# A change to a kernel

A Trainium2 kernel in Tile for eight cores. Each change is traced through the code before it is run; then its result is given, and at the end why.

## The inputs

From the reference program:

~~~python
kernel_name = 'mk_conv_seq_d4_conv_nchw512_2cd87b'
~~~

The reference program's inputs, by name, type and shape, before any split over the cores:

~~~text
x: bfloat16 [4, 512, 32, 32]
L0_conv_Wp: bfloat16 [1536, 512]
L0_conv_bp: bfloat16 [1536]
L0_conv_Wo: bfloat16 [512, 512]
L0_conv_bo: bfloat16 [512]
L1_conv_wq: bfloat16 [64, 512]
L1_conv_bq: bfloat16 [64]
L1_conv_wk: bfloat16 [64, 512]
L1_conv_bk: bfloat16 [64]
L1_conv_wv: bfloat16 [512, 512]
L1_conv_bv: bfloat16 [512]
L1_conv_gamma: bfloat16 [1]
L2_conv_norm_w: bfloat16 [512]
L2_conv_w_qkv: bfloat16 [1536, 512]
L2_conv_b_qkv: bfloat16 [1536]
L2_conv_w_proj: bfloat16 [512, 512]
L2_conv_b_proj: bfloat16 [512]
L3_conv_norm_w: bfloat16 [512]
L3_conv_norm_b: bfloat16 [512]
L3_conv_qkv_w: bfloat16 [1536, 512]
L3_conv_qkv_b: bfloat16 [1536]
L3_conv_proj_w: bfloat16 [512, 512]
L3_conv_proj_b: bfloat16 [512]
~~~

## The kernel

This version passes the check below. Parts that the changes do not touch are left out, as marked.

~~~python
import math
from concourse import bass, mybir
from concourse.masks import make_identity
from concourse.replica_groups import get_cc_xor_peer_info
F32 = mybir.dt.float32
BF = mybir.dt.bfloat16
AF = mybir.ActivationFunctionType
ALU = mybir.AluOpType
AX = mybir.AxisListType
POOL = mybir.EngineType.Pool
SP = mybir.EngineType.SP
NARM = 512
ds = bass.ds
def input_shard_spec():
    return {}
def _bits(m):
    return bin(m).count("1")
def kernel(tc, ins, outs):
    nc = tc.nc
    pid = nc.partition_id()
    par = pid % 2
    oth = 1 - par
    bat = pid // 2
    V, S, G, T = nc.vector, nc.scalar, nc.gpsimd, nc.tensor
    mm = T.matmul
    def vec1(name):
        return ins[name][:]
    with (
# ... lines 29 to 33 left out
    ):
        S.preload_act_table_set("natural_log_exp_and_others")
        rs_r = cp.tile([128, 2, 512], BF, name="rs_r")
        sx_r = cp.tile([128, 8], F32, name="sx_r")
        kx_r = cp.tile([128, 4, 64], BF, name="kx_r")
        sk_r = cp.tile([64, 1], F32, name="sk_r")
        AB = cp.tile([128, 10, 8, 64], BF, name="AB")
        xc_r = cp.tile([128, 4, 512], BF, name="xc_r")
        rk_r = cp.tile([128, 8], F32, name="rk_r")
        u_r = cp.tile([128, 4, 512], BF, name="u_r")
        x3_r = cp.tile([128, 4, 512], BF, name="x3_r")
        sta_r = cp.tile([128, 4, 6], F32, name="sta_r")
        r3_r = cp.tile([128, 4, 2, 128], BF, name="r3_r")
        fin = nc.dram_tensor("fin", (4, 7, 128, 4, 128), BF, kind="Internal")
        shared = [t[:] for t in (rs_r, sx_r, kx_r, sk_r, AB, xc_r, rk_r, u_r, x3_r, sta_r, r3_r)]
        shared += [fin[:, :, :, :, :]]
        with tc.collective(replica_groups=[list(range(8))], shared_outs=shared, sems=56) as cc:
            sem_i = [0]
            def next_sem():
                sem_i[0] += 1
                return cc.sems[sem_i[0] - 1]
            def pair_send(pairs):
                sem = next_sem()
                for arm in tc.SwitchCoreId([POOL], n=NARM):
                    pi = get_cc_xor_peer_info(arm.logical, 1, node_id_4=arm.node_id_4)
                    for d, s in pairs:
                        cc.remote_dma(d, s, remote_sem=sem, pid=pi.peer_pid,
                                      routing_id=pi.peer_routing_id, dma_engine_mask=pi.peer_dma_mask)
                cc.wait_inc(sem, 16 * len(pairs), acquire=[d for d, _ in pairs])
            xr = ins["x"][:, :, :, :].rearrange("b (t p) h w -> p b t (h w)", p=128)
            x_own = cp.tile([128, 4, 512], BF, name="x_own")
            x_oth = cp.tile([128, 4, 512], BF, name="x_oth")
            wn0 = cp.tile([128, 6, 512], BF, name="wn0", tag="wn")
# ... lines 67 to 70 left out
            vq = cp.tile([2, 128], BF, name="vq")
# ... lines 72 to 75 left out
            ident = cp.tile([128, 128], BF, name="ident")
            make_identity(nc, ident[:])
            ones_c = cp.tile([128, 128], BF, name="ones_c")
            V.memset(ones_c[:], 1.0 / 512)
            ones_b = cp.tile([128, 128], BF, name="ones_b")
            V.memset(ones_b[:], 1.0)
            gmat = cp.tile([128, 128], F32, name="gmat")
            G.memset(gmat[:], 1.0 / 16)
            G.affine_select(out=gmat[:], in_=gmat[:], compare_op=ALU.is_ge, fill=0.0, base=0,
                            pattern=[[-16, 8], [0, 16]], channel_multiplier=1)
            G.affine_select(out=gmat[:], in_=gmat[:], compare_op=ALU.is_ge, fill=0.0, base=15,
                            pattern=[[16, 8], [0, 16]], channel_multiplier=-1)
            warm = psP.tile([128, 512], F32, name="pp")
            for _ in range(36):
                mm(warm[:, 0:128], lhsT=ones_b[:], rhs=ones_b[:], start=True, stop=True)
            vt = cp.tile([64, 128], BF, name="vt")
            V.memset(vt[:], 0.0)
            V_BO, V_BV0, V_BQ1, V_W2, V_BQ2, V_BV2, V_BP2, V_W3, V_B3, V_BQ3, V_BV3, V_BP3 = (
                0, 4, 8, 9, 13, 17, 21, 25, 29, 33, 35, 39)
            def vrow(r0, src, n):
                ld(out=vt[r0:r0 + n, :], in_=src)
            def rows(name):
                return vec1(name).rearrange("(a p) -> a p", p=128)
            def load_nat(name, tag):
                t = cp.tile([128, 4, 512], BF, name=tag, tag="nat", bufs=2)
                ld(out=t[:], in_=ins[name][:, :].rearrange("(i p) c -> p i c", p=128))
                return t
            def load_colperm(name, tag):
                t = cp.tile([128, 4, 512], BF, name=tag, tag="nat", bufs=2)
                src = ins[name][:, :].rearrange("(i p) c -> p i c", p=128)
                ld(out=t[:, :, 0:256], in_=src[:, :, ds(par * 256, 256)])
                ld(out=t[:, :, 256:512], in_=src[:, :, ds(oth * 256, 256)])
                return t
# ... lines 109 to 120 left out
            vrow(V_BQ3, b3[ds(par * 2, 2), :], 2)
            vrow(V_BV3, b3[ds(8 + par * 2, 2), :], 2)
            vrow(V_BV3 + 2, b3[ds(8 + oth * 2, 2), :], 2)
            vrow(V_BP3, rows("L3_conv_proj_b"), 4)
            w2q = cp.tile([128, 4, 512], BF, name="w2q")
            w2v = cp.tile([128, 4, 512], BF, name="w2v")
            w2ks = cp.tile([128, 4, 64], BF, name="w2ks")
            wps = cp.tile([64, 512], BF, name="wps")
            wbs = cp.tile([128, 64], BF, name="wbs")
# ... lines 130 to 136 left out
            wqkn = cp.tile([128, 512], BF, name="wqkn")
            ld(out=wqkn[0:64, :], in_=ins["L1_conv_wq"][:, :])
            ld(out=wqkn[64:128, :], in_=ins["L1_conv_wk"][:, :])
            bkr = cp.tile([1, 64], BF, name="bkr")
            ld(out=bkr[:], in_=vec1("L1_conv_bk").rearrange("(a p) -> a p", a=1))
            wvn = load_nat("L1_conv_wv", "wvn")
            bv1 = cp.tile([64, 512], BF, name="bv1")
            ld(out=bv1[:], in_=vec1("L1_conv_bv").partition_broadcast(64))
            gam = cp.tile([128, 1], BF, name="gam")
            ld(out=gam[:], in_=vec1("L1_conv_gamma").partition_broadcast(128))
            w3n = cp.tile([128, 6, 512], BF, name="w3n", tag="wn")
            w3src = ins["L3_conv_qkv_w"][:, :].rearrange("(t g i p) c -> p t g i c", t=3, g=2, p=128)
            for t in range(3):
                ld(out=w3n[:, 2 * t:2 * t + 2, :], in_=w3src[:, t, ds(par, 1), :, :])
            wp3n = load_colperm("L3_conv_proj_w", "wp3n")
            def bank(shape, dt=F32, pool=psM):
                return pool.tile(shape, dt, name="mm" if pool is psM else "pp")
            def transpose4(src_blocks, pool=psM):
                pt = bank([128, 4, 128], BF, pool)
                for i, s in enumerate(src_blocks):
                    T.transpose(pt[:, i, :], s, ident[:])
                return pt
            wT0 = cp.tile([128, 4, 3, 4, 64], BF, name="wT0", tag="wT")
            qT = [cp.tile([128, 2, 512], BF, name=f"qT{j}", tag=f"q{j}") for j in range(2)]
            kT = [cp.tile([128, 2, 512], BF, name=f"kT{j}", tag=f"k{j}") for j in range(2)]
            v_sb = cp.tile([128, 8, 4, 65], BF, name="v_sb", tag="v")
            V.memset(v_sb[:, :, :, 64:65], 1.0)
            vec = cp.tile([128, 64], F32, name="vec")
            vecb = cp.tile([128, 64], BF, name="vecb")
            vqc = cp.tile([128, 2], F32, name="vqc")
            xh = [x_own, x_oth]
            def wt0_tile(i):
                pt = transpose4([wn0[:, i, b * 128:(b + 1) * 128] for b in range(4)], psP if i > 2 else psM)
                for s in range(2):
                    h, t = divmod(2 * i + s, 3)
                    V.tensor_copy(wT0[:, :, t, h, :], pt[:, :, s * 64:(s + 1) * 64])
            def l0_qk(j, t, half):
                ps = bank([128, 512])
                for b in range(4):
                    mm(ps[:], lhsT=wT0[:, b, t, 2 * j:2 * j + 2, :], rhs=xh[half][:, b, :], start=b == 0, stop=b == 3)
                if t == 0:
                    V.tensor_scalar_add(qT[j][:, half, :], ps[:], vqc[:, j:j + 1])
                else:
                    V.tensor_copy(kT[j][:, half, :], ps[:])
            def l0_v(nt):
                ps = bank([128, 256])
                half, o = divmod(nt, 4)
                for b in range(4):
                    mm(ps[:], lhsT=xh[half][:, b, o * 128:(o + 1) * 128], rhs=wT0[:, b, 2, :, :], start=b == 0, stop=b == 3)
                V.tensor_copy(v_sb[:, nt, :, 0:64], ps[:].rearrange("p (h d) -> p h d", h=4))
# ... lines 187 to 191 left out
            den0 = cp.tile([128, 8, 4], F32, name="den0")
            rs_s = cp.tile([128, 2, 512], BF, name="rs_s", tag="rs")
            rs_o = cp.tile([128, 2, 512], BF, name="rs_o", tag="ro")
            def l0_scores(j, half):
                pT = wp.tile([128, 8, 2, 512], BF, name="pT", bufs=3)
                for kt in range(8):
                    s = psS.tile([128, 2, 512], F32, name="s")
                    kh, ko = divmod(kt, 4)
                    for h in range(2):
                        hs = slice(h * 64, (h + 1) * 64)
                        mm(s[:, h, :], lhsT=kT[j][hs, kh, ko * 128:(ko + 1) * 128], rhs=qT[j][hs, half, :], start=True, stop=True)
                    S.activation(pT[:, kt, :, :], s[:], AF.Exp, scale=0.125)
                return pT
            def l0_av(j, half, pT):
                rq = wp.tile([128, 4, 128], BF, name="rq")
                for h in range(2):
                    av = bank([128, 4, 65])
                    for qt in range(4):
                        for kt in range(8):
                            mm(av[:, qt, :], lhsT=pT[:, kt, h, qt * 128:(qt + 1) * 128], rhs=v_sb[:, kt, 2 * j + h, :],
                               start=kt == 0, stop=kt == 7)
                    k = (j * 2 + half) * 2 + h
                    V.tensor_copy(den0[:, k, :], av[:, :, 64])
                    rec = wp.tile([128, 4], F32, name="rec")
                    V.reciprocal(rec[:], den0[:, k, :])
                    V.tensor_tensor(rq[:, :, h * 64:(h + 1) * 64], av[:, :, 0:64],
                                    rec[:].unsqueeze(2).to_broadcast([128, 4, 64]), op=ALU.mult)
                pt = transpose4([rq[:, qt, :] for qt in range(4)])
                dst = rs_s if half else rs_o
                V.tensor_copy(dst[:, j, :], pt[:].rearrange("p a b -> p (a b)"))
                if half:
                    pair_send([(rs_r[:, j, :], rs_s[:, j, :])])
# ... lines 224 to 245 left out
            ab = cp.tile([128, 10, 64], BF, name="ab")
            G.memset(ab[:, 8:10, :], 0.0)
            wpsT = cp.tile([128, 4, 64], BF, name="wpsT")
# ... lines 249 to 267 left out
            cc.remote_dma_broadcast_einops(AB[:], ab[:],
                                           remote_sem=sem, repeat="R p t f -> S p t R f")
            cc.wait_inc(sem, 16, acquire=[AB[:]])
            l0_av(1, 1, p11)
            woT = cp.tile([128, 4, 512], BF, name="woT")
            wqkT = cp.tile([128, 4, 128], BF, name="wqkT")
            wvT = cp.tile([128, 4, 512], BF, name="wvT")
            w3T = cp.tile([128, 4, 6, 128], BF, name="w3T", tag="wT")
            wp3T = cp.tile([128, 4, 512], BF, name="wp3T")
            def prep_T(dst, nat, cpy):
                for i in range(4):
                    pt = transpose4([nat[:, i, b * 128:(b + 1) * 128] for b in range(4)], psP)
                    cpy(dst[:, :, i * 128:(i + 1) * 128], pt[:])
            prep_T(woT, won, V.tensor_copy)
            pbo = bank([128, 4], F32, psP)
# ... lines 283 to 286 left out
            bo = cp.tile([128, 4], F32, name="bo")
# ... lines 288 to 292 left out
            x1 = cp.tile([128, 4, 512], BF, name="x1", tag="x1")
            sx = cp.tile([128, 8], F32, name="sx")
            chunks = [(0, rs_o[:, 0, :]), (2, rs_r[:, 0, :]), (3, rs_r[:, 1, :]), (1, rs_o[:, 1, :])]
            for ct in range(4):
                ps = bank([128, 512])
                for n, (w, r) in enumerate(chunks):
                    mm(ps[:], lhsT=woT[:, w, ct * 128:(ct + 1) * 128], rhs=r, start=n == 0, stop=n == 3)
                V.scalar_tensor_tensor(x1[:, ct, :], ps[:], bo[:, ct:ct + 1], x_own[:, ct, :], op0=ALU.add, op1=ALU.add,
                                       accum_out=sx[:, ct:ct + 1])
            kf = cp.tile([128, 4, 64], BF, name="kf")
            psk_ = bank([128, 4, 64])
            for nt in range(4):
                for b in range(4):
                    mm(psk_[:, nt, :], lhsT=x1[:, b, nt * 128:(nt + 1) * 128], rhs=wqkT[:, b, 64:128], start=b == 0, stop=False)
                mm(psk_[:, nt, :], lhsT=ones_b[0:1, :], rhs=bkr[:], start=False, stop=True)
            spk = cp.tile([128, 512], F32, name="spk", tag="rb")[:, 0:256]
            pskf = psk_[:].rearrange("p a b -> p (a b)")
            V.tensor_scalar_min(spk, pskf, 40.0)
            S.activation(spk, spk, AF.Exp)
            S.activation(spk, spk, AF.Ln, bias=1.0)
            V.tensor_tensor(kf[:].rearrange("p a b -> p (a b)"), spk, pskf, op=ALU.max)
            xT = cp.tile([128, 4, 512], BF, name="xT", tag="sq")
            for nt in range(4):
                pt = transpose4([x1[:, b, nt * 128:(nt + 1) * 128] for b in range(4)], psP if nt % 2 else psM)
                S.copy(xT[:, nt, :], pt[:].rearrange("p a b -> p (a b)"))
            psk = bank([128, 4, 64])
            for ct in range(4):
                for nt in range(4):
                    mm(psk[:, ct, :], lhsT=xT[:, nt, ct * 128:(ct + 1) * 128], rhs=kf[:, nt, :], start=nt == 0, stop=nt == 3)
            kfx = cp.tile([128, 4, 64], BF, name="kfx")
# ... lines 323 to 326 left out
            sk = cp.tile([64, 1], F32, name="sk")
            V.tensor_copy(sk[:], pss[:])
            pair_send([(kx_r[:], kfx[:]), (sk_r[:], sk[:])])
            bq1 = vec[0:64, V_BQ1:V_BQ1 + 1]
            qf = cp.tile([64, 512], F32, name="qf")
            qfb = cp.tile([64, 512], BF, name="qfb")
            psq = psS.tile([128, 2, 512], F32, name="s")
            for b in range(4):
                mm(psq[0:64, 0, :], lhsT=wqkT[:, b, 0:64], rhs=x1[:, b, :], start=b == 0, stop=b == 3)
            qe = wp.tile([128, 512], F32, name="tt", bufs=3)[0:64]
            ql = wp.tile([128, 512], F32, name="tt", bufs=3)[0:64]
            qt_ = wp.tile([128, 512], F32, name="tt", bufs=3)[0:64]
            V.tensor_scalar(qe, psq[0:64, 0, :], bq1, 40.0, op0=ALU.add, op1=ALU.min)
            S.activation(qe, qe, AF.Exp)
            S.activation(ql, qe, AF.Ln, bias=1.0)
            G.tensor_scalar(qt_, qe, -0.5, 1.0, op0=ALU.mult, op1=ALU.add)
            G.tensor_tensor(qt_, qt_, qe, op=ALU.mult)
            V.tensor_tensor(ql, ql, qt_, op=ALU.max)
            V.scalar_tensor_tensor(qf[:], psq[0:64, 0, :], bq1, ql, op0=ALU.add, op1=ALU.max)
            V.tensor_copy(qfb[:], qf[:])
            mx1 = cp.tile([128, 2, 4, 512], BF, name="mx1", tag="p2x")[:, 0]
            V.tensor_tensor(mx1[:, :, 0:256], x1[:, :, 0:256], x1[:, :, 256:512], op=ALU.max)
            V.tensor_tensor(mx1[:, :, 0:128], mx1[:, :, 0:128], mx1[:, :, 128:256], op=ALU.max)
            V.tensor_reduce(sx[:, 4:8], mx1[:, :, 0:128], axis=AX.X, op=ALU.max)
            pair_send([(sx_r[:], sx[:])])
            skf = cp.tile([64, 1], F32, name="skf")
            V.tensor_tensor(skf[:], sk[:], sk_r[:], op=ALU.add)
            skb = cp.tile([64, 64], BF, name="skb")
# ... lines 355 to 361 left out
            kv = cp.tile([64, 512], BF, name="kv")
            V.scalar_tensor_tensor(kv[:], bv1[:], skf[:], pkv[:], op0=ALU.mult, op1=ALU.add)
            rn = cp.tile([128, 512], F32, name="rn", tag="rb")[0:64]
            S.activation(rn, psd[:], AF.Ln)
            S.activation(rn, rn, AF.Exp, scale=-1.0)
            qn = cp.tile([64, 512], BF, name="qn")
            V.tensor_tensor(qn[:], qf[:], rn, op=ALU.mult)
            gt = cp.tile([128, 12], F32, name="gt")
# ... lines 370 to 372 left out
            gg = cp.tile([128, 4], F32, name="gg")
            V.tensor_scalar_mul(gg[:], gt[:, 8:12], gam[:])
            x2 = cp.tile([128, 4, 512], BF, name="x2")
            for ct in range(4):
                ps = bank([128, 512])
                mm(ps[:], lhsT=kv[:, ct * 128:(ct + 1) * 128], rhs=qn[:], start=True, stop=True)
                V.scalar_tensor_tensor(x2[:, ct, :], ps[:], gg[:, ct:ct + 1], x1[:, ct, :], op0=ALU.mult, op1=ALU.add)
            prep_T(wp3T, wp3n, V.tensor_copy)
            for i in range(6):
                pt = transpose4([w3n[:, i, b * 128:(b + 1) * 128] for b in range(4)], psP)
                V.tensor_copy(w3T[:, :, i, :], pt[:])
            pbp = bank([128, 4], F32, psP)
            for m in range(4):
                for d in range(4):
                    mm(pbp[:, m:m + 1], lhsT=wp3T[:, d, m * 128:(m + 1) * 128], rhs=vecb[:, V_BV3 + d:V_BV3 + 1 + d], start=d == 0, stop=d == 3)
            pb = cp.tile([128, 4], F32, name="pb")
            V.tensor_tensor(pb[:], pbp[:], vec[:, V_BP3:V_BP3 + 4], op=ALU.add)
            xc = cp.tile([128, 4, 512], BF, name="xc")
            sq = cp.tile([128, 4, 512], BF, name="sq", tag="sq")
# ... lines 392 to 402 left out
            kb = cp.tile([128, 4], BF, name="kb")
            ob = cp.tile([128, 4], F32, name="ob")
# ... lines 405 to 410 left out
            eps2 = cp.tile([128, 1], F32, name="eps2")
            V.memset(eps2[:], 1e-5)
            rb = cp.tile([128, 512], F32, name="rb", tag="rb")
            S.activation(rb[:], psb[:], AF.Ln, bias=eps2[:])
            S.activation(rb[:], rb[:], AF.Exp, scale=-0.5)
            g = cp.tile([128, 4, 512], BF, name="g", tag="x1")
# ... lines 417 to 428 left out
            rt = cp.tile([128, 4], F32, name="rt")
            S.activation(rt[:], pst[:, 0:4], AF.Ln, bias=eps2[:])
            S.activation(rt[:], rt[:], AF.Exp, scale=-0.5)
            rk = cp.tile([128, 8], F32, name="rk")
# ... lines 433 to 435 left out
            u_o = cp.tile([128, 4, 512], BF, name="u_o")
# ... lines 437 to 442 left out
            p2 = cp.tile([128, 8, 512], BF, name="p2", tag="p2")
            pa = cp.tile([128, 4, 512], BF, name="pa", tag="sq")
            for kt in range(8):
                kx_, rk_, o = (xc, rk, kt) if kt < 4 else (xc_r, rk_r, kt - 4)
                s = psS.tile([128, 2, 512], F32, name="s")
                for m in range(4):
                    mm(s[:, 0, :], lhsT=kx_[:, m, o * 128:(o + 1) * 128], rhs=g[:, m, :], start=m == 0, stop=m == 3)
                S.activation(p2[:, kt, :], s[:, 0, :], AF.Exp, scale=rk_[:, o:o + 1], bias=rk_[:, 4 + o:5 + o])
                if kt % 2:
                    V.tensor_tensor(pa[:, kt // 2, :], p2[:, kt - 1, :], p2[:, kt, :], op=ALU.add)
                if kt % 4 == 3:
                    k = kt // 2
                    V.tensor_tensor(pa[:, k - 1, :], pa[:, k - 1, :], pa[:, k, :], op=ALU.add)
            psd = bank([128, 512])
            mm(psd[:], lhsT=ones_b[:], rhs=pa[:, 0, :], start=True, stop=False)
            mm(psd[:], lhsT=ones_b[:], rhs=pa[:, 2, :], start=False, stop=True)
            rden = cp.tile([128, 512], F32, name="rden", tag="rb")
            S.activation(rden[:], psd[:], AF.Ln)
            S.activation(rden[:], rden[:], AF.Exp, scale=-1.0)
            x3 = cp.tile([128, 4, 512], BF, name="x3")
            sta = cp.tile([128, 4, 2, 6], F32, name="sta")
            sta_o = cp.tile([128, 4, 6], F32, name="sta_o")
            xn = cp.tile([128, 2, 4, 512], BF, name="xn", tag="p2x")
            mv = cp.tile([128, 4, 2], F32, name="mv")
            def l2_out(o):
                ps = bank([128, 512])
                for kt in range(8):
                    ut, k = (u_o, kt) if kt < 4 else (u_r, kt - 4)
                    mm(ps[:], lhsT=ut[:, k, o * 128:(o + 1) * 128], rhs=p2[:, kt, :], start=kt == 0, stop=kt == 7)
                tt = wp.tile([128, 512], F32, name="tt", bufs=3)
                V.tensor_tensor(tt[:], ps[:], rden[:], op=ALU.mult)
                V.scalar_tensor_tensor(x3[:, o, :], tt[:], ob[:, o:o + 1], x2[:, o, :], op0=ALU.add, op1=ALU.add)
                V.bn_stats(sta_o[:, o, :], x3[:, o, :])
            def l3_norm(q):
                os = slice(2 * q, 2 * q + 2)
                V.tensor_copy(sta[:, os, 0, :], sta_o[:, os, :])
                V.tensor_copy(sta[:, os, 1, :], sta_r[:, os, :])
                ge = wp.tile([128, 2, 2], F32, name="ge")
                for o in (2 * q, 2 * q + 1):
                    V.bn_aggr(mv[:, o, :], sta[:, o, :, :])
                V.tensor_copy(ge[:, 0, :], mv[:, os, 0])
                V.tensor_tensor(ge[:, 1, :], mv[:, os, 0], mv[:, os, 0], op=ALU.mult)
                V.tensor_tensor(ge[:, 1, :], ge[:, 1, :], mv[:, os, 1], op=ALU.add)
                psg = psS.tile([128, 2, 512], F32, name="s")[:, 0, 0:4]
                mm(psg, lhsT=gmat[:], rhs=ge[:].rearrange("p a b -> p (a b)"), start=True, stop=True)
                gs = wp.tile([128, 2, 2], F32, name="gs")
                V.tensor_copy(gs[:].rearrange("p a b -> p (a b)"), psg)
                gv = wp.tile([128, 2], F32, name="gv")
                V.tensor_tensor(gv[:], gs[:, 0, :], gs[:, 0, :], op=ALU.mult)
                V.tensor_tensor(gv[:], gs[:, 1, :], gv[:], op=ALU.subtract)
                S.activation(gv[:], gv[:], AF.Ln, bias=eps2[:])
                S.activation(gv[:], gv[:], AF.Exp, scale=-0.5)
                ga = wp.tile([128, 2, 2], F32, name="ga")
                V.tensor_tensor(ga[:, 0, :], gv[:], vec[:, V_W3 + 2 * q:V_W3 + 2 * q + 2], op=ALU.mult)
                V.tensor_tensor(ga[:, 1, :], gs[:, 0, :], ga[:, 0, :], op=ALU.mult)
                V.tensor_tensor(ga[:, 1, :], vec[:, V_B3 + 2 * q:V_B3 + 2 * q + 2], ga[:, 1, :], op=ALU.subtract)
                for k in range(2):
                    b = 2 * q + k
                    V.tensor_scalar(xn[:, 0, b, :], x3[:, b, :], ga[:, 0, k:k + 1], ga[:, 1, k:k + 1], op0=ALU.mult, op1=ALU.add)
                    S.activation(xn[:, 1, b, :], x3_r[:, b, :], AF.Identity, scale=ga[:, 0, k:k + 1], bias=ga[:, 1, k:k + 1])
            for q in range(2):
                for o in (2 * q, 2 * q + 1):
                    l2_out(o)
                os = slice(2 * q, 2 * q + 2)
                pair_send([(sta_r[:, os, :], sta_o[:, os, :]), (x3_r[:, os, :], x3[:, os, :])])
                l3_norm(q)
            q3 = [cp.tile([128, 2, 512], BF, name=f"q3{h}", tag=f"q{h}") for h in range(2)]
            k3 = [cp.tile([128, 2, 512], BF, name=f"k3{h}", tag=f"k{h}") for h in range(2)]
            v3 = cp.tile([128, 8, 2, 129], BF, name="v3", tag="v")
            V.memset(v3[:, :, :, 128:129], 1.0)
            def l3_qk(h, t):
                ps = psS.tile([128, 2, 512], F32, name="s")
                for half in range(2):
                    for b in range(4):
                        mm(ps[:, half, :], lhsT=w3T[:, b, 2 * t + h, :], rhs=xn[:, half, b, :], start=b == 0, stop=b == 3)
                if t == 0:
                    V.tensor_scalar_add(q3[h][:], ps[:], vec[:, V_BQ3 + h:V_BQ3 + 1 + h])
                else:
                    V.tensor_copy(k3[h][:], ps[:])
            def l3_v(nt):
                half, o = divmod(nt, 4)
                ps = bank([128, 2, 128])
                for b in range(4):
                    mm(ps[:], lhsT=xn[:, half, b, o * 128:(o + 1) * 128], rhs=w3T[:, b, 4:6, :], start=b == 0, stop=b == 3)
                V.tensor_copy(v3[:, nt, :, 0:128], ps[:])
            den3 = cp.tile([128, 8, 2], F32, name="den3")
            r3_s = cp.tile([128, 4, 2, 128], BF, name="r3_s", tag="rs")
            r3_o = cp.tile([128, 4, 2, 128], BF, name="r3_o", tag="ro")
            fo = cp.tile([128, 4, 4, 128], BF, name="fo", tag="x1")
            sc3 = 1.0 / math.sqrt(128.0)
            out = outs[0][:, :, :, :].rearrange("b (t p) h w -> p b t (h w)", p=128)
            def l3_scores(c):
                pT = wp.tile([128, 8, 2, 2, 256], BF, name="pT", bufs=3)
                for kt in range(8):
                    s = psS.tile([128, 2, 512], F32, name="s")
                    kh, ko = divmod(kt, 4)
                    for h in range(2):
                        mm(s[:, h, :], lhsT=k3[h][:, kh, ko * 128:(ko + 1) * 128], rhs=q3[h][:, :, c * 256:(c + 1) * 256], start=True, stop=True)
                    S.activation(pT[:, kt, :, :, :].rearrange("p a b c -> p a (b c)"), s[:], AF.Exp, scale=sc3)
                return pT
            def l3_av(c, pT):
                q = slice((c % 2) * 128, (c % 2 + 1) * 128)
                for half in (1, 0):
                    dst = r3_s if half else r3_o
                    rq = wp.tile([128, 2, 128], BF, name="rq3")
                    av = bank([128, 2, 129])
                    for h in range(2):
                        for kt in range(8):
                            mm(av[:, h, :], lhsT=pT[:, kt, h, half, q], rhs=v3[:, kt, h, :], start=kt == 0, stop=kt == 7)
                    dd = den3[:, c * 2 + half, :]
                    V.tensor_copy(dd, av[:, :, 128])
                    rec = wp.tile([128, 2], F32, name="rec3")
                    V.reciprocal(rec[:], dd)
                    V.tensor_tensor(rq[:], av[:, :, 0:128], rec[:].unsqueeze(2).to_broadcast([128, 2, 128]), op=ALU.mult)
                    pt = bank([128, 2, 128], BF, psP)
                    for h in range(2):
                        T.transpose(pt[:, h, :], rq[:, h, :], ident[:])
                    V.tensor_copy(dst[:, c], pt[:])
                    if half:
                        pair_send([(r3_r[:, c], r3_s[:, c])])
            def l3_out(c):
                chunks = [(0, r3_o[:, c, 0, :]), (1, r3_o[:, c, 1, :]), (2, r3_r[:, c, 0, :]), (3, r3_r[:, c, 1, :])]
                for o in range(4):
                    ps = bank([128, 128])
                    for n, (w, r) in enumerate(chunks):
                        mm(ps[:], lhsT=wp3T[:, w, o * 128:(o + 1) * 128], rhs=r, start=n == 0, stop=n == 3)
                    V.scalar_tensor_tensor(fo[:, c, o, :], ps[:], pb[:, o:o + 1], x3[:, o, c * 128:(c + 1) * 128], op0=ALU.add, op1=ALU.add)
                fsem = [next_sem() for _ in range(7)]
                for arm in tc.SwitchCoreId([POOL], n=NARM):
                    r = arm.logical % 8
                    if r:
                        pi = get_cc_xor_peer_info(arm.logical, r, node_id_4=arm.node_id_4)
                        cc.remote_dma(fin[c, r - 1], fo[:, c], remote_sem=fsem[r - 1], pid=pi.peer_pid,
                                      routing_id=pi.peer_routing_id, dma_engine_mask=pi.peer_dma_mask)
                for arm in tc.SwitchCoreId([POOL, SP], n=NARM):
                    if arm.logical % 8 == 0:
                        for r in range(8):
                            if r:
                                pi = get_cc_xor_peer_info(arm.logical + r, r, node_id_4=arm.node_id_4)
                                cc.wait_inc(fsem[r - 1], _bits(pi.peer_dma_mask), acquire=[fin[c, r - 1]])
                            b, h = divmod(r, 2)
                            nc.sync.dma_start(out=out[:, b, :, h * 512 + c * 128:h * 512 + (c + 1) * 128],
                                              in_=fin[c, r - 1] if r else fo[:, c])
            for h in range(2):
                l3_qk(h, 1)
# ... lines 588 to 601 left out
~~~

## The check

Each version is built for the chip and then run in the instruction-level simulator with its race detector on. The run must end, and the outputs must be finite and agree with the reference within bounds. A version can fail by a data race, a semaphore race, a deadlock, NaN or inf, wrong values, a read of memory that it has not written, or a refusal by the build. The simulator fills memory that was never written with NaN and refuses most reads of bytes that still belong to an earlier tile. Tile gives a tile its slot at its first write; tiles of one tag take their slots in the order in which the code first writes them, while other ready work may be reordered; a deadlock over slots is found when the kernel is built.

## Change 1, to the kernel above

~~~diff
--- before.py
+++ after.py
@@ -42,10 +42,10 @@
         rk_r = cp.tile([128, 8], F32, name="rk_r")
         u_r = cp.tile([128, 4, 512], BF, name="u_r")
         x3_r = cp.tile([128, 4, 512], BF, name="x3_r")
-        sta_r = cp.tile([128, 4, 6], F32, name="sta_r")
-        r3_r = cp.tile([128, 4, 2, 128], BF, name="r3_r")
-        fin = nc.dram_tensor("fin", (4, 7, 128, 4, 128), BF, kind="Internal")
-        shared = [t[:] for t in (rs_r, sx_r, kx_r, sk_r, AB, xc_r, rk_r, u_r, x3_r, sta_r, r3_r)]
+        st_r = cp.tile([128, 4, 2], F32, name="st_r")
+        r3_r = cp.tile([128, 4, 2, 256], BF, name="r3_r")
+        fin = nc.dram_tensor("fin", (4, 7, 128, 2, 256), BF, kind="Internal")
+        shared = [t[:] for t in (rs_r, sx_r, kx_r, sk_r, AB, xc_r, rk_r, u_r, x3_r, st_r, r3_r)]
         shared += [fin[:, :, :, :, :]]
         with tc.collective(replica_groups=[list(range(8))], shared_outs=shared, sems=56) as cc:
             sem_i = [0]
@@ -80,7 +80,7 @@
             ones_b = cp.tile([128, 128], BF, name="ones_b")
             V.memset(ones_b[:], 1.0)
             gmat = cp.tile([128, 128], F32, name="gmat")
-            G.memset(gmat[:], 1.0 / 16)
+            G.memset(gmat[:], 1.0 / 16384)
             G.affine_select(out=gmat[:], in_=gmat[:], compare_op=ALU.is_ge, fill=0.0, base=0,
                             pattern=[[-16, 8], [0, 16]], channel_multiplier=1)
             G.affine_select(out=gmat[:], in_=gmat[:], compare_op=ALU.is_ge, fill=0.0, base=15,
@@ -121,7 +121,7 @@
             vrow(V_BQ3, b3[ds(par * 2, 2), :], 2)
             vrow(V_BV3, b3[ds(8 + par * 2, 2), :], 2)
             vrow(V_BV3 + 2, b3[ds(8 + oth * 2, 2), :], 2)
-            vrow(V_BP3, rows("L3_conv_proj_b"), 4)
+            vrow(V_BP3, rows("L3_conv_proj_b")[ds(par * 2, 2), :], 2)
             w2q = cp.tile([128, 4, 512], BF, name="w2q")
             w2v = cp.tile([128, 4, 512], BF, name="w2v")
             w2ks = cp.tile([128, 4, 64], BF, name="w2ks")
@@ -137,8 +137,9 @@
             wqkn = cp.tile([128, 512], BF, name="wqkn")
             ld(out=wqkn[0:64, :], in_=ins["L1_conv_wq"][:, :])
             ld(out=wqkn[64:128, :], in_=ins["L1_conv_wk"][:, :])
-            bkr = cp.tile([1, 64], BF, name="bkr")
-            ld(out=bkr[:], in_=vec1("L1_conv_bk").rearrange("(a p) -> a p", a=1))
+            bkr = cp.tile([128, 64], BF, name="bkr")
+            G.memset(bkr[:], 0.0)
+            ld(out=bkr[0:1, :], in_=vec1("L1_conv_bk").rearrange("(a p) -> a p", a=1))
             wvn = load_nat("L1_conv_wv", "wvn")
             bv1 = cp.tile([64, 512], BF, name="bv1")
             ld(out=bv1[:], in_=vec1("L1_conv_bv").partition_broadcast(64))
@@ -148,7 +149,10 @@
             w3src = ins["L3_conv_qkv_w"][:, :].rearrange("(t g i p) c -> p t g i c", t=3, g=2, p=128)
             for t in range(3):
                 ld(out=w3n[:, 2 * t:2 * t + 2, :], in_=w3src[:, t, ds(par, 1), :, :])
-            wp3n = load_colperm("L3_conv_proj_w", "wp3n")
+            wp3n = cp.tile([128, 2, 512], BF, name="wp3n")
+            p3src = ins["L3_conv_proj_w"][:, :].rearrange("(i p) c -> p i c", p=128)
+            ld(out=wp3n[:, :, 0:256], in_=p3src[:, ds(par * 2, 2), ds(par * 256, 256)])
+            ld(out=wp3n[:, :, 256:512], in_=p3src[:, ds(par * 2, 2), ds(oth * 256, 256)])
             def bank(shape, dt=F32, pool=psM):
                 return pool.tile(shape, dt, name="mm" if pool is psM else "pp")
             def transpose4(src_blocks, pool=psM):
@@ -273,9 +277,9 @@
             wqkT = cp.tile([128, 4, 128], BF, name="wqkT")
             wvT = cp.tile([128, 4, 512], BF, name="wvT")
             w3T = cp.tile([128, 4, 6, 128], BF, name="w3T", tag="wT")
-            wp3T = cp.tile([128, 4, 512], BF, name="wp3T")
-            def prep_T(dst, nat, cpy):
-                for i in range(4):
+            wp3T = cp.tile([128, 4, 256], BF, name="wp3T")
+            def prep_T(dst, nat, cpy, n=4):
+                for i in range(n):
                     pt = transpose4([nat[:, i, b * 128:(b + 1) * 128] for b in range(4)], psP)
                     cpy(dst[:, :, i * 128:(i + 1) * 128], pt[:])
             prep_T(woT, won, V.tensor_copy)
@@ -292,6 +296,7 @@
             l0_av(1, 0, p10)
             x1 = cp.tile([128, 4, 512], BF, name="x1", tag="x1")
             sx = cp.tile([128, 8], F32, name="sx")
+            xT = cp.tile([128, 4, 512], BF, name="xT", tag="sq")
             chunks = [(0, rs_o[:, 0, :]), (2, rs_r[:, 0, :]), (3, rs_r[:, 1, :]), (1, rs_o[:, 1, :])]
             for ct in range(4):
                 ps = bank([128, 512])
@@ -300,21 +305,21 @@
                 V.scalar_tensor_tensor(x1[:, ct, :], ps[:], bo[:, ct:ct + 1], x_own[:, ct, :], op0=ALU.add, op1=ALU.add,
                                        accum_out=sx[:, ct:ct + 1])
             kf = cp.tile([128, 4, 64], BF, name="kf")
-            psk_ = bank([128, 4, 64])
+            psk_ = psS.tile([128, 2, 512], F32, name="s")
+            pskf = psk_[:, 0, 0:256]
             for nt in range(4):
-                for b in range(4):
-                    mm(psk_[:, nt, :], lhsT=x1[:, b, nt * 128:(nt + 1) * 128], rhs=wqkT[:, b, 64:128], start=b == 0, stop=False)
-                mm(psk_[:, nt, :], lhsT=ones_b[0:1, :], rhs=bkr[:], start=False, stop=True)
+                o = slice(nt * 64, (nt + 1) * 64)
+                mm(pskf[:, o], lhsT=ones_b[:], rhs=bkr[:], start=True, stop=False)
+                for b in range(4):
+                    mm(pskf[:, o], lhsT=x1[:, b, nt * 128:(nt + 1) * 128], rhs=wqkT[:, b, 64:128], start=False, stop=b == 3)
+            for ct in range(4):
+                pt = transpose4([x1[:, ct, nt * 128:(nt + 1) * 128] for nt in range(4)])
+                (S.copy if ct % 2 else V.tensor_copy)(xT[:, :, ct * 128:(ct + 1) * 128], pt[:])
             spk = cp.tile([128, 512], F32, name="spk", tag="rb")[:, 0:256]
-            pskf = psk_[:].rearrange("p a b -> p (a b)")
             V.tensor_scalar_min(spk, pskf, 40.0)
             S.activation(spk, spk, AF.Exp)
             S.activation(spk, spk, AF.Ln, bias=1.0)
             V.tensor_tensor(kf[:].rearrange("p a b -> p (a b)"), spk, pskf, op=ALU.max)
-            xT = cp.tile([128, 4, 512], BF, name="xT", tag="sq")
-            for nt in range(4):
-                pt = transpose4([x1[:, b, nt * 128:(nt + 1) * 128] for b in range(4)], psP if nt % 2 else psM)
-                S.copy(xT[:, nt, :], pt[:].rearrange("p a b -> p (a b)"))
             psk = bank([128, 4, 64])
             for ct in range(4):
                 for nt in range(4):
@@ -328,26 +333,22 @@
             V.tensor_copy(sk[:], pss[:])
             pair_send([(kx_r[:], kfx[:]), (sk_r[:], sk[:])])
             bq1 = vec[0:64, V_BQ1:V_BQ1 + 1]
-            qf = cp.tile([64, 512], F32, name="qf")
             qfb = cp.tile([64, 512], BF, name="qfb")
             psq = psS.tile([128, 2, 512], F32, name="s")
             for b in range(4):
                 mm(psq[0:64, 0, :], lhsT=wqkT[:, b, 0:64], rhs=x1[:, b, :], start=b == 0, stop=b == 3)
-            qe = wp.tile([128, 512], F32, name="tt", bufs=3)[0:64]
-            ql = wp.tile([128, 512], F32, name="tt", bufs=3)[0:64]
-            qt_ = wp.tile([128, 512], F32, name="tt", bufs=3)[0:64]
+            qe = wp.tile([128, 512], F32, name="tt")[0:64]
             V.tensor_scalar(qe, psq[0:64, 0, :], bq1, 40.0, op0=ALU.add, op1=ALU.min)
             S.activation(qe, qe, AF.Exp)
-            S.activation(ql, qe, AF.Ln, bias=1.0)
-            G.tensor_scalar(qt_, qe, -0.5, 1.0, op0=ALU.mult, op1=ALU.add)
-            G.tensor_tensor(qt_, qt_, qe, op=ALU.mult)
-            V.tensor_tensor(ql, ql, qt_, op=ALU.max)
-            V.scalar_tensor_tensor(qf[:], psq[0:64, 0, :], bq1, ql, op0=ALU.add, op1=ALU.max)
-            V.tensor_copy(qfb[:], qf[:])
+            S.activation(qe, qe, AF.Ln, bias=1.0)
+            V.scalar_tensor_tensor(qfb[:], psq[0:64, 0, :], bq1, qe, op0=ALU.add, op1=ALU.max)
             mx1 = cp.tile([128, 2, 4, 512], BF, name="mx1", tag="p2x")[:, 0]
-            V.tensor_tensor(mx1[:, :, 0:256], x1[:, :, 0:256], x1[:, :, 256:512], op=ALU.max)
-            V.tensor_tensor(mx1[:, :, 0:128], mx1[:, :, 0:128], mx1[:, :, 128:256], op=ALU.max)
-            V.tensor_reduce(sx[:, 4:8], mx1[:, :, 0:128], axis=AX.X, op=ALU.max)
+            w = 256
+            while w >= 64:
+                src = x1 if w == 256 else mx1
+                G.tensor_tensor(mx1[:, :, 0:w], src[:, :, 0:w], src[:, :, w:2 * w], op=ALU.max)
+                w //= 2
+            V.tensor_reduce(sx[:, 4:8], mx1[:, :, 0:64], axis=AX.X, op=ALU.max)
             pair_send([(sx_r[:], sx[:])])
             skf = cp.tile([64, 1], F32, name="skf")
             V.tensor_tensor(skf[:], sk[:], sk_r[:], op=ALU.add)
@@ -365,7 +366,7 @@
             S.activation(rn, psd[:], AF.Ln)
             S.activation(rn, rn, AF.Exp, scale=-1.0)
             qn = cp.tile([64, 512], BF, name="qn")
-            V.tensor_tensor(qn[:], qf[:], rn, op=ALU.mult)
+            V.tensor_tensor(qn[:], qfb[:], rn, op=ALU.mult)
             gt = cp.tile([128, 12], F32, name="gt")
             V.tensor_tensor(gt[:, 0:4], sx[:, 0:4], sx_r[:, 0:4], op=ALU.add)
             V.tensor_tensor(gt[:, 4:8], sx[:, 4:8], sx_r[:, 4:8], op=ALU.max)
@@ -377,16 +378,18 @@
                 ps = bank([128, 512])
                 mm(ps[:], lhsT=kv[:, ct * 128:(ct + 1) * 128], rhs=qn[:], start=True, stop=True)
                 V.scalar_tensor_tensor(x2[:, ct, :], ps[:], gg[:, ct:ct + 1], x1[:, ct, :], op0=ALU.mult, op1=ALU.add)
-            prep_T(wp3T, wp3n, V.tensor_copy)
+            prep_T(wp3T, wp3n, V.tensor_copy, 2)
             for i in range(6):
                 pt = transpose4([w3n[:, i, b * 128:(b + 1) * 128] for b in range(4)], psP)
                 V.tensor_copy(w3T[:, :, i, :], pt[:])
-            pbp = bank([128, 4], F32, psP)
-            for m in range(4):
+            pbp = bank([128, 2], F32, psP)
+            for m in range(2):
                 for d in range(4):
                     mm(pbp[:, m:m + 1], lhsT=wp3T[:, d, m * 128:(m + 1) * 128], rhs=vecb[:, V_BV3 + d:V_BV3 + 1 + d], start=d == 0, stop=d == 3)
-            pb = cp.tile([128, 4], F32, name="pb")
-            V.tensor_tensor(pb[:], pbp[:], vec[:, V_BP3:V_BP3 + 4], op=ALU.add)
+            pb = cp.tile([128, 2], F32, name="pb")
+            V.tensor_tensor(pb[:], pbp[:], vec[:, V_BP3:V_BP3 + 2], op=ALU.add)
+            w3neg = cp.tile([128, 4], F32, name="w3neg")
+            V.tensor_scalar_mul(w3neg[:], vec[:, V_W3:V_W3 + 4], -1.0)
             xc = cp.tile([128, 4, 512], BF, name="xc")
             sq = cp.tile([128, 4, 512], BF, name="sq", tag="sq")
             psm = bank([128, 512])
@@ -448,64 +451,53 @@
                 for m in range(4):
                     mm(s[:, 0, :], lhsT=kx_[:, m, o * 128:(o + 1) * 128], rhs=g[:, m, :], start=m == 0, stop=m == 3)
                 S.activation(p2[:, kt, :], s[:, 0, :], AF.Exp, scale=rk_[:, o:o + 1], bias=rk_[:, 4 + o:5 + o])
-                if kt % 2:
+                if kt in (1, 3, 5):
                     V.tensor_tensor(pa[:, kt // 2, :], p2[:, kt - 1, :], p2[:, kt, :], op=ALU.add)
-                if kt % 4 == 3:
-                    k = kt // 2
-                    V.tensor_tensor(pa[:, k - 1, :], pa[:, k - 1, :], pa[:, k, :], op=ALU.add)
+                if kt == 3:
+                    V.tensor_tensor(pa[:, 0, :], pa[:, 0, :], pa[:, 1, :], op=ALU.add)
             psd = bank([128, 512])
-            mm(psd[:], lhsT=ones_b[:], rhs=pa[:, 0, :], start=True, stop=False)
-            mm(psd[:], lhsT=ones_b[:], rhs=pa[:, 2, :], start=False, stop=True)
+            for n, t_ in enumerate((pa[:, 0, :], pa[:, 2, :], p2[:, 6, :], p2[:, 7, :])):
+                mm(psd[:], lhsT=ones_b[:], rhs=t_, start=n == 0, stop=n == 3)
             rden = cp.tile([128, 512], F32, name="rden", tag="rb")
             S.activation(rden[:], psd[:], AF.Ln)
             S.activation(rden[:], rden[:], AF.Exp, scale=-1.0)
             x3 = cp.tile([128, 4, 512], BF, name="x3")
-            sta = cp.tile([128, 4, 2, 6], F32, name="sta")
-            sta_o = cp.tile([128, 4, 6], F32, name="sta_o")
+            st = cp.tile([128, 4, 2], F32, name="st")
             xn = cp.tile([128, 2, 4, 512], BF, name="xn", tag="p2x")
-            mv = cp.tile([128, 4, 2], F32, name="mv")
+            sqj = cp.tile([128, 512], BF, name="sqj")
             def l2_out(o):
                 ps = bank([128, 512])
                 for kt in range(8):
                     ut, k = (u_o, kt) if kt < 4 else (u_r, kt - 4)
                     mm(ps[:], lhsT=ut[:, k, o * 128:(o + 1) * 128], rhs=p2[:, kt, :], start=kt == 0, stop=kt == 7)
-                tt = wp.tile([128, 512], F32, name="tt", bufs=3)
+                tt = wp.tile([128, 512], F32, name="tt")
                 V.tensor_tensor(tt[:], ps[:], rden[:], op=ALU.mult)
-                V.scalar_tensor_tensor(x3[:, o, :], tt[:], ob[:, o:o + 1], x2[:, o, :], op0=ALU.add, op1=ALU.add)
-                V.bn_stats(sta_o[:, o, :], x3[:, o, :])
-            def l3_norm(q):
-                os = slice(2 * q, 2 * q + 2)
-                V.tensor_copy(sta[:, os, 0, :], sta_o[:, os, :])
-                V.tensor_copy(sta[:, os, 1, :], sta_r[:, os, :])
-                ge = wp.tile([128, 2, 2], F32, name="ge")
-                for o in (2 * q, 2 * q + 1):
-                    V.bn_aggr(mv[:, o, :], sta[:, o, :, :])
-                V.tensor_copy(ge[:, 0, :], mv[:, os, 0])
-                V.tensor_tensor(ge[:, 1, :], mv[:, os, 0], mv[:, os, 0], op=ALU.mult)
-                V.tensor_tensor(ge[:, 1, :], ge[:, 1, :], mv[:, os, 1], op=ALU.add)
-                psg = psS.tile([128, 2, 512], F32, name="s")[:, 0, 0:4]
-                mm(psg, lhsT=gmat[:], rhs=ge[:].rearrange("p a b -> p (a b)"), start=True, stop=True)
-                gs = wp.tile([128, 2, 2], F32, name="gs")
-                V.tensor_copy(gs[:].rearrange("p a b -> p (a b)"), psg)
-                gv = wp.tile([128, 2], F32, name="gv")
-                V.tensor_tensor(gv[:], gs[:, 0, :], gs[:, 0, :], op=ALU.mult)
-                V.tensor_tensor(gv[:], gs[:, 1, :], gv[:], op=ALU.subtract)
-                S.activation(gv[:], gv[:], AF.Ln, bias=eps2[:])
+                V.scalar_tensor_tensor(x3[:, o, :], tt[:], ob[:, o:o + 1], x2[:, o, :], op0=ALU.add, op1=ALU.add,
+                                       accum_out=st[:, o, 0:1])
+                S.activation(sqj[:], x3[:, o, :], AF.Square, accum_out=st[:, o, 1:2])
+            def l3_norm(b):
+                psg = bank([128, 2], F32, psP)
+                mm(psg[:], lhsT=gmat[:], rhs=st[:, b, :], start=True, stop=False)
+                mm(psg[:], lhsT=gmat[:], rhs=st_r[:, b, :], start=False, stop=True)
+                gs = wp.tile([128, 2], F32, name="gs")
+                V.tensor_copy(gs[:], psg[:])
+                gv = wp.tile([128, 1], F32, name="gv")
+                V.scalar_tensor_tensor(gv[:], gs[:, 0:1], gs[:, 0:1], gs[:, 1:2], op0=ALU.mult, op1=ALU.subtract)
+                S.activation(gv[:], gv[:], AF.Ln, scale=-1.0, bias=eps2[:])
                 S.activation(gv[:], gv[:], AF.Exp, scale=-0.5)
-                ga = wp.tile([128, 2, 2], F32, name="ga")
-                V.tensor_tensor(ga[:, 0, :], gv[:], vec[:, V_W3 + 2 * q:V_W3 + 2 * q + 2], op=ALU.mult)
-                V.tensor_tensor(ga[:, 1, :], gs[:, 0, :], ga[:, 0, :], op=ALU.mult)
-                V.tensor_tensor(ga[:, 1, :], vec[:, V_B3 + 2 * q:V_B3 + 2 * q + 2], ga[:, 1, :], op=ALU.subtract)
-                for k in range(2):
-                    b = 2 * q + k
-                    V.tensor_scalar(xn[:, 0, b, :], x3[:, b, :], ga[:, 0, k:k + 1], ga[:, 1, k:k + 1], op0=ALU.mult, op1=ALU.add)
-                    S.activation(xn[:, 1, b, :], x3_r[:, b, :], AF.Identity, scale=ga[:, 0, k:k + 1], bias=ga[:, 1, k:k + 1])
-            for q in range(2):
-                for o in (2 * q, 2 * q + 1):
-                    l2_out(o)
-                os = slice(2 * q, 2 * q + 2)
-                pair_send([(sta_r[:, os, :], sta_o[:, os, :]), (x3_r[:, os, :], x3[:, os, :])])
-                l3_norm(q)
+                ga = wp.tile([128, 3], F32, name="ga")
+                V.tensor_tensor(ga[:, 0:1], gv[:], vec[:, V_W3 + b:V_W3 + b + 1], op=ALU.mult)
+                V.tensor_tensor(ga[:, 1:2], gv[:], w3neg[:, b:b + 1], op=ALU.mult)
+                V.scalar_tensor_tensor(ga[:, 2:3], gs[:, 0:1], ga[:, 1:2], vec[:, V_B3 + b:V_B3 + b + 1], op0=ALU.mult, op1=ALU.add)
+                for src, g_ in ((x3, par), (x3_r, oth)):
+                    V.tensor_scalar(xn[:, ds(g_, 1), b, :], src[:, b, :].unsqueeze(1), ga[:, 0:1], ga[:, 2:3], op0=ALU.mult, op1=ALU.add)
+            for o in range(4):
+                l2_out(o)
+                pair_send([(st_r[:, o, :], st[:, o, :]), (x3_r[:, o, :], x3[:, o, :])])
+                l3_norm(o)
+            xres = cp.tile([128, 2, 2, 512], BF, name="xres", tag="x1")
+            for src, g_ in ((x3, par), (x3_r, oth)):
+                ld(out=xres[:, :, ds(g_, 1), :], in_=src[:, ds(par * 2, 2), :].unsqueeze(2))
             q3 = [cp.tile([128, 2, 512], BF, name=f"q3{h}", tag=f"q{h}") for h in range(2)]
             k3 = [cp.tile([128, 2, 512], BF, name=f"k3{h}", tag=f"k{h}") for h in range(2)]
             v3 = cp.tile([128, 8, 2, 129], BF, name="v3", tag="v")
@@ -526,47 +518,45 @@
                     mm(ps[:], lhsT=xn[:, half, b, o * 128:(o + 1) * 128], rhs=w3T[:, b, 4:6, :], start=b == 0, stop=b == 3)
                 V.tensor_copy(v3[:, nt, :, 0:128], ps[:])
             den3 = cp.tile([128, 8, 2], F32, name="den3")
-            r3_s = cp.tile([128, 4, 2, 128], BF, name="r3_s", tag="rs")
-            r3_o = cp.tile([128, 4, 2, 128], BF, name="r3_o", tag="ro")
-            fo = cp.tile([128, 4, 4, 128], BF, name="fo", tag="x1")
+            r3_o = cp.tile([128, 4, 2, 256], BF, name="r3_o")
+            fo = cp.tile([128, 4, 2, 256], BF, name="fo")
             sc3 = 1.0 / math.sqrt(128.0)
             out = outs[0][:, :, :, :].rearrange("b (t p) h w -> p b t (h w)", p=128)
             def l3_scores(c):
-                pT = wp.tile([128, 8, 2, 2, 256], BF, name="pT", bufs=3)
+                pT = wp.tile([128, 8, 2, 512], BF, name="pT", bufs=3)
                 for kt in range(8):
                     s = psS.tile([128, 2, 512], F32, name="s")
                     kh, ko = divmod(kt, 4)
                     for h in range(2):
-                        mm(s[:, h, :], lhsT=k3[h][:, kh, ko * 128:(ko + 1) * 128], rhs=q3[h][:, :, c * 256:(c + 1) * 256], start=True, stop=True)
-                    S.activation(pT[:, kt, :, :, :].rearrange("p a b c -> p a (b c)"), s[:], AF.Exp, scale=sc3)
+                        mm(s[:, h, :], lhsT=k3[h][:, kh, ko * 128:(ko + 1) * 128], rhs=q3[h][:, c, :], start=True, stop=True)
+                    S.activation(pT[:, kt, :, :], s[:], AF.Exp, scale=sc3)
                 return pT
             def l3_av(c, pT):
-                q = slice((c % 2) * 128, (c % 2 + 1) * 128)
-                for half in (1, 0):
-                    dst = r3_s if half else r3_o
+                for h in range(2):
                     rq = wp.tile([128, 2, 128], BF, name="rq3")
                     av = bank([128, 2, 129])
-                    for h in range(2):
+                    for q in range(2):
+                        qs = slice((c % 2 * 2 + q) * 128, (c % 2 * 2 + q + 1) * 128)
                         for kt in range(8):
-                            mm(av[:, h, :], lhsT=pT[:, kt, h, half, q], rhs=v3[:, kt, h, :], start=kt == 0, stop=kt == 7)
-                    dd = den3[:, c * 2 + half, :]
+                            mm(av[:, q, :], lhsT=pT[:, kt, h, qs], rhs=v3[:, kt, h, :], start=kt == 0, stop=kt == 7)
+                    dd = den3[:, c * 2 + h, :]
                     V.tensor_copy(dd, av[:, :, 128])
                     rec = wp.tile([128, 2], F32, name="rec3")
                     V.reciprocal(rec[:], dd)
                     V.tensor_tensor(rq[:], av[:, :, 0:128], rec[:].unsqueeze(2).to_broadcast([128, 2, 128]), op=ALU.mult)
                     pt = bank([128, 2, 128], BF, psP)
-                    for h in range(2):
-                        T.transpose(pt[:, h, :], rq[:, h, :], ident[:])
-                    V.tensor_copy(dst[:, c], pt[:])
-                    if half:
-                        pair_send([(r3_r[:, c], r3_s[:, c])])
+                    for q in range(2):
+                        T.transpose(pt[:, q, :], rq[:, q, :], ident[:])
+                    V.tensor_copy(r3_o[:, c, h, :], pt[:].rearrange("p a b -> p (a b)"))
+                pair_send([(r3_r[:, c], r3_o[:, c])])
             def l3_out(c):
                 chunks = [(0, r3_o[:, c, 0, :]), (1, r3_o[:, c, 1, :]), (2, r3_r[:, c, 0, :]), (3, r3_r[:, c, 1, :])]
-                for o in range(4):
-                    ps = bank([128, 128])
+                ps = bank([128, 2, 256])
+                for o in range(2):
                     for n, (w, r) in enumerate(chunks):
-                        mm(ps[:], lhsT=wp3T[:, w, o * 128:(o + 1) * 128], rhs=r, start=n == 0, stop=n == 3)
-                    V.scalar_tensor_tensor(fo[:, c, o, :], ps[:], pb[:, o:o + 1], x3[:, o, c * 128:(c + 1) * 128], op0=ALU.add, op1=ALU.add)
+                        mm(ps[:, o, :], lhsT=wp3T[:, w, o * 128:(o + 1) * 128], rhs=r, start=n == 0, stop=n == 3)
+                    V.scalar_tensor_tensor(fo[:, c, o, :], ps[:, o, :], pb[:, o:o + 1],
+                                           xres[:, o, c // 2, c % 2 * 256:(c % 2 + 1) * 256], op0=ALU.add, op1=ALU.add)
                 fsem = [next_sem() for _ in range(7)]
                 for arm in tc.SwitchCoreId([POOL], n=NARM):
                     r = arm.logical % 8
@@ -581,7 +571,7 @@
                                 pi = get_cc_xor_peer_info(arm.logical + r, r, node_id_4=arm.node_id_4)
                                 cc.wait_inc(fsem[r - 1], _bits(pi.peer_dma_mask), acquire=[fin[c, r - 1]])
                             b, h = divmod(r, 2)
-                            nc.sync.dma_start(out=out[:, b, :, h * 512 + c * 128:h * 512 + (c + 1) * 128],
+                            nc.sync.dma_start(out=out[:, b, 2 * h:2 * h + 2, c * 256:(c + 1) * 256],
                                               in_=fin[c, r - 1] if r else fo[:, c])
             for h in range(2):
                 l3_qk(h, 1)
~~~

### Trace

1. Hunks in order.
   - `st_r` replaces `sta_r`. `r3_r` doubles to `[128, 4, 2, 256]`. `fin` is `(4, 7, 128, 2, 256)`.
   - `gmat` becomes 1/16384. `V_BP3` loads two rows. `bkr` becomes 128 rows, zeroed.
   - `wp3n` leaves tag `nat`. `wp3T` halves. `prep_T` gains `n`.
   - `psk_` moves to `psS`, and its bias matmul goes first. `xT` is built by channel block.
   - `qf` goes, the small-value guard goes, and `tt` loses `bufs=3`. The max tree moves to GpSimd.
   - The `psd` sum takes four matmuls.
   - Statistics become sums in `st`, with `sqj` as scratch. There are four sends instead of two.
   - `xn` is indexed by `par`/`oth`. `xres` takes tag `x1`.
   - `r3_o` and `fo` are untagged, and `r3_s` goes. Layer 3 now splits the output by channel.

2. Bias and key features. `G.memset(bkr[:], 0.0)` comes before `ld(out=bkr[0:1, :])` on overlapping bytes, so Tile orders them. `ones_b.T @ bkr` sums 128 rows, of which only row 0 is non-zero, giving the bias. For nt=0 the slice is 0:64, for nt=3 it is 192:256. Each `start=True` clears the bank's bits, as the Trainium skill's PSUM page states, but not its data. The earlier slice's group has already stopped, so nothing is lost.

3. `xT`: for ct=0, `pt[:, nt, :]` holds token block nt and channels 0:128, stored at `xT[:, :, 0:128]`; ct=3 fills 384:512. The reader `xT[:, nt, ct * 128:...]` matches.

4. Query features. Dropping the guard leaves `Ln(1+e)`, which rounds to zero only for very negative inputs. The `kf` path already computes softplus this way. `psd` sums many features, and its lines are left out. No NaN follows from the printed lines.

5. Max tree: w=256 reads x1; w=128 and w=64 read mx1; w=32 ends the loop. The reduction covers 0:64. Operands are SBUF, and each Q7 core keeps its own partitions. Vector reads the result across engines, for which Tile emits the wait.

6. `psd`: `pa[:, 0]` holds kt 0 to 3, `pa[:, 2]` holds 4 and 5, and `p2` 6 and 7 enter directly. All eight are present once.

7. Normalisation. Sixteen channels times 1024 tokens is 16384, and each statistic is a sum over 512 own plus 512 peer tokens. `gv = mean*mean - E[x²]`, then `scale=-1.0` gives var + eps. `ga[:, 2]` is b − mean·rstd·w. The signs agree. `accum_out` with add/add is the form already used for `sx`. Both `st` columns are written before the send reads them.

8. Is `st_r` or `x3_r` overwritten early? Block o is sent once, on its own semaphore, and acquired by that wait before `l3_norm(o)`. The `xres` loads come after all four waits.

9. Semaphores: visible uses are 2 (l0), 1 (AB), 1 (kx and sk), 1 (sx), 4 (x3), 4 (r3) and 28 (`fsem`), that is 41 of 56. The sends in the left-out lines are not counted. The change adds two.

10. Layer 3 indices. With c=0 and q=1 the slice is 128:256 of half 0; with c=3 and q=1 it is 384:512 of half 1. `xres[:, o, c // 2, ...]` uses the same global halves. Output `2*h:2*h+2` is the core's channel pair, matching `wp3n` rows `par * 2`. `ps` of `[128, 2, 256]` F32 is exactly 2 KiB. Group o=0 stops before o=1 starts, and Tile serialises the Vector read in that bank. `den3` reaches index 7.

11. Slots: tag `x1` carries x1, g, xres in write order. `g` ends with the layer 2 scores, before `xres` is written. No cycle appears.

12. Space. New untagged tiles call for a byte sum per partition, one slot per tag in `cp` but two for `nat`.
   - Receive tiles: 2048+32+512+32+10240+4096+32+4096+4096+32+4096 = 29312.
   - x_own, x_oth, wn, vq: 14592, total 43904. ident, ones_c, ones_b, gmat, vt: 1536, total 45440.
   - nat 8192; w2q, w2v, w2ks, wps, wbs 9856: total 63488. wqkn, bkr, bv1, gam 2208; wp3n 2048: total 67744.
   - wT 6144; four q/k tags 8192; v 4160; vec, vecb, vqc 416: total 86656.
   - den0, rs, ro 4224; ab, wpsT 1792: total 92672. woT, wqkT, wvT, wp3T 11264: total 103936.
   - bo, sx, x1, sq 8256; kf, rb, kfx, sk 3104: total 115296. qfb, p2x 9216: total 124512.
   - skf, skb, kv, qn, gt, gg 2304; x2, xc 8192; pb, w3neg, kb, ob, eps2, rt, rk 224: total 135232.
   - u_o, p2 12288; x3, st, sqj 5152: total 152672. den3, r3_o, fo 8256: total 160928.
   - `pT` is 8·2·512·2 = 16384, times 3 = 49152: total 210080.

13. Remaining `wp` tiles: `tt` 2048, `rq` 1024, `rq3` 512, plus small ones. At one buffer each that is at least 213664. The Trainium skill's SBUF page gives 224 KiB less 16 KiB of descriptor scratch, about 208 KiB or 212992. The sum is over by 672 bytes at the smallest depth. With two buffers it is near 217250, over by about 4 KiB. Left-out tiles can only add.

14. Does the same count fit before the change? Taking off r3_r 2048, wp3n 2048, fo and r3_o 8192, sqj 1024, and adding wp3T 2048, qf 2048 and about 350 for statistics, `cp` is near 152060. With `pT` and `tt` at three slots it is near 207360. Two buffers of `rq` and `rq3` bring it to about 210430, under 212992. The count agrees with a version that builds. The savings on `qf`, `tt` and `wp3T` do not pay for the untagged `fo`, `r3_o`, `wp3n` and the wider `r3_r`.

15. Weighing: dataflow, indices, semaphores and slot order close. The one open fault is SBUF space, met at allocation before any run and on every schedule. The doubt is that the limit is stated as approximate and the `wp` depth is not printed. The forecast is a refusal for lack of space.

Verdict before the run: the build refuses it (chance of passing: 36 in 100).

### Result

The version was refused by the build.

~~~text
AssertionError: tensor_tensor on nc.gpsimd: max with in0 dt.bfloat16, in1 dt.bfloat16 and out dt.bfloat16 has no Pool-engine datapath: with a floating-point out the Pool engine runs only pow, or add, subtract and mult on floating-point inputs (neuron-cc: NCC_IBIR766 "the Pool engine only supports pow/add/subtract/mult for float TensorTensor", or NCC_IXCG966 / NCC_IXCG083 when in0 is a 32- or 64-bit integer); use nc.vector.tensor_tensor
~~~

## Trying a fix

The message says that `tensor_tensor` on `nc.gpsimd` has no Pool datapath for max with two bf16 inputs and a bf16 output: there, a floating-point output allows only pow, or add, subtract and mult. `G` is `nc.gpsimd`. The change moved the max tree to `G.tensor_tensor(mx1[:, :, 0:w], ..., op=ALU.max)`, where `x1` and `mx1` are both `BF`, so the first pass, at w=256, already meets the refusal. Passes 128 and 64 would meet it too. Step 5 checked widths and partitions but not the operation. The tree needs an engine with an elementwise max. `V` ran the same max on the same tiles before, and the message names it. One letter keeps the new three-level loop and the reduction over 64. No other printed line gives `G` a max.

~~~diff
--- before.py
+++ after.py
@@ -347,5 +347,5 @@
             while w >= 64:
                 src = x1 if w == 256 else mx1
-                G.tensor_tensor(mx1[:, :, 0:w], src[:, :, 0:w], src[:, :, w:2 * w], op=ALU.max)
+                V.tensor_tensor(mx1[:, :, 0:w], src[:, :, 0:w], src[:, :, w:2 * w], op=ALU.max)
                 w //= 2
             V.tensor_reduce(sx[:, 4:8], mx1[:, :, 0:64], axis=AX.X, op=ALU.max)
~~~

All three max passes now run on Vector, which performed the first two before the change; the third has the same in-place form. No tile, semaphore or value is added. The refusal came while the code was being read, before slots were placed, so it may hide the space fault of steps 12 to 14: at least 213664 bytes against about 212992. That count weighs heavily and keeps the chance below even. Chance of passing: 35 in 100.

The patched version was refused by the build.

~~~text
ValueError: Not enough space for pool "work" with 55.3125 kb per partition, max_allocated=0 in MemoryType.SB. There was 50.6875 kb per partition left
Pool allocated at kernel.py:30
~~~

### A second try, on top of the first

The first fault is gone; the space fault of steps 12 to 14, which it hid, now shows. Pool `work` needs 55.3125 KiB (56640 bytes), with 50.6875 KiB (51904) left: 4736 too many. Recounted, `wp` holds `pT` 49152, and at two buffers `tt` 4096, `rq` 2048, `rq3` 1024 and five small tiles 320, which makes 56640. The change filled `cp` with untagged tiles: `r3_o` and `fo` add 4096 bytes each, where smaller or shared slots served before. One shared tile is not enough. Tag `wn` has a 6144-byte slot whose tenants, `wn0` and `w3n`, end with the `w3T` transposes. Tag `sq` has 4096, last used by `pa`, which ends with the `psd` matmuls. Both ends come before layer 3, so these slots serve without shrinking any buffer depth.

~~~diff
--- before.py
+++ after.py
@@ -519,6 +519,6 @@
                 V.tensor_copy(v3[:, nt, :, 0:128], ps[:])
             den3 = cp.tile([128, 8, 2], F32, name="den3")
-            r3_o = cp.tile([128, 4, 2, 256], BF, name="r3_o")
-            fo = cp.tile([128, 4, 2, 256], BF, name="fo")
+            r3_o = cp.tile([128, 4, 2, 256], BF, name="r3_o", tag="wn")
+            fo = cp.tile([128, 4, 2, 256], BF, name="fo", tag="sq")
             sc3 = 1.0 / math.sqrt(128.0)
             out = outs[0][:, :, :, :].rearrange("b (t p) h w -> p b t (h w)", p=128)
~~~

Sharing frees 8192 bytes, so 58.6875 KiB is left against 55.3125 and 3456 bytes stay spare. Neither tile outgrows its slot, and both are first written after their predecessors' last printed reads, so no slot cycle is expected. Both are only sources of remote sends and have no later tenant. What remains is what no run has reached yet: the slices indexed by `par` and `oth`, the new statistics, and left-out lines that may use either tag. Chance of passing: 77 in 100.

The patched version passed the check.

The run confirms that both refusals are gone and the outputs pass the check; the patched version was not run on a chip. The two patches cure one fault each. Together they give up the GpSimd placement of the max tree and the separate slots of `r3_o` and `fo`. "Both are only sources of remote sends" is false: `l3_out` also reads `r3_o`, and `nc.sync.dma_start` reads `fo`. Tag `nat`, with 4096-byte slots, looks like another place, if its left-out readers have ended.

## Why change 1 failed

The first rule is the build's: Pool's floating-point `tensor_tensor` has a short list of operations, and max is not in it. Before the change, `V.tensor_tensor` took the maxima, and the one floating-point `G.tensor_tensor` printed, on `qt_`, was a multiplication. The Trainium skill lists elementwise max under VectorE.

The second rule is the allocator's: all slots of a pool, each tag's largest tile times its buffers, must fit in what the earlier pools leave of a partition. Tagged `fo` and smaller layer 3 tiles kept the earlier kernel inside. The build refuses either fault, so no program exists and nothing reaches a chip.

The trace in hindsight. The forecast of a refusal held, and both faults were real, but the one reported first was missed. Step 5 checked memory, partitions and waits, "Operands are SBUF", and never whether Pool runs max on bf16. Step 15 is false in "The one open fault is SBUF space": the max was open too, and it was met earlier.

Steps 12 to 14 were borne out by the second refusal. The work pool's figure fits two buffers, the depth that step 13 left open. Its "near 217250" leaves out five small tiles, 320 bytes. With them the total is 217568, by the message's figures over by 4736. The patched version shares slots for `r3_o` and `fo`, which takes off 8192.

To carry over. When a change moves an elementwise op from `V` to `G`, check that Pool has that operation for the dtypes: by this message, a floating-point `tensor_tensor` there is limited to pow, add, subtract and mult, so max is refused. One refusal can hide another, so a byte count that does not fit stays open until a build has placed the pools.
